# A change to a kernel

A Trainium2 kernel in raw Bass. Each change is traced through the code before it is run; then its result is given, and at the end why.

## The inputs

The reference program's inputs, by name, type and shape:

~~~text
L0_attn_x: float32 [1, 4096, 256]
L0_attn_in_ln_w: float32 [256]
L0_attn_in_ln_b: float32 [256]
L0_attn_q_ln_w: float32 [256]
L0_attn_q_ln_b: float32 [256]
L0_attn_k_ln_w: float32 [256]
L0_attn_k_ln_b: float32 [256]
L0_attn_out_ln_w: float32 [256]
L0_attn_out_ln_b: float32 [256]
L0_attn_W_in: float32 [256, 1024]
L0_attn_W_out: float32 [512, 256]
L0_attn_Wq: float32 [256, 512]
L0_attn_bq: float32 [512]
L0_attn_Wk: float32 [256, 512]
L0_attn_bk: float32 [512]
L0_attn_smear_factor: float32 [16]
L0_attn_log_scale: float32 [16]
L0_ffn_wqkv: float32 [2, 256, 1536]
L0_ffn_q_scale: float32 [2, 64]
L0_ffn_k_scale: float32 [2, 64]
L0_ffn_wo: float32 [2, 512, 256]
L0_ffn_ln_g: float32 [2, 256]
L0_ffn_ln_b: float32 [2, 256]
L0_ffn_w1: float32 [2, 256, 1364]
L0_ffn_b1: float32 [2, 1364]
L0_ffn_w2: float32 [2, 682, 256]
L0_ffn_b2: float32 [2, 256]
~~~

## The kernel

This version passes the check below. Parts that the changes do not touch are left out, as marked.

~~~python
from contextlib import ExitStack
import numpy as np
import concourse.bass as bass
from concourse import mybir
F32 = mybir.dt.float32
F32R = mybir.dt.float32r
ALU = mybir.AluOpType
ACT = mybir.ActivationFunctionType
AX_X = mybir.AxisListType.X
P = 128
D = 256
DC = D // P
TOKENS = 4096
NW = TOKENS // P
LAYERS = 2
NORM_ROWS = 10 * DC
UNITS = LAYERS * NW
EPS = 1e-5
MH, MD = 16, 32
ME = MH * MD
MG = ME // P
MR = P // MD
MV = MD + 1
H, HD = 8, 64
E = H * HD
HP = H // 2
QK_SCALE = 8.0
HID = int(D * 4 * 2 / 3)
HC = -(-HID // P)
HIDP = HC * P
TAIL = HID - (HC - 1) * P
ROWS = NORM_ROWS + LAYERS * 2 * HC
MASKED = -1e30
STEP_HEADS = {"a0": (0, 2), "a1": (1, 3), "b0": (4, 6), "b1": (5, 7)}
# ... lines 35 to 54 left out
    before = np.where(i >= j, f(0), f(MASKED)).astype(f)
# ... lines 56 to 62 left out
    at, n = {}, 0
    for name, a in parts.items():
        at[name] = (n, n + a.shape[1])
# ... lines 66 to 78 left out
    def __init__(self, k, c, low):
        self.k, self.c, self.low = k, c, low
        self.parity = c % 2
    def number(self):
        return 2 * self.k + self.c
    def back(self, d):
        return Unit(self.k, self.c - d, self.low - d)
    def exists(self):
        return self.low >= 0
    def turn(self):
        return self.k + self.c // 2
class Steps:
    def __init__(self, sem, names):
        self.sem, self.names, self.next = sem, names.split(), 0
    def done(self, name):
        assert self.names[self.next] == name, (self.names[self.next], name)
        self.next = (self.next + 1) % len(self.names)
        return self.sem
    def at(self, name, unit):
        return len(self.names) * unit.number() + self.names.index(name) + 1
def build(nc, x_d, in_w, in_b, q_w, q_b, k_w, k_b, out_w, out_b, W_in, W_out, Wq, bq, Wk, bk,
          smear, log_scale, wqkv, q_scale, k_scale, wo, ln_g, ln_b, w1, b1, w2, b2,
          table_d, rot_d, table_at, out_d):
    TW = table_d.shape[1]
    x2_d = nc.dram_tensor("x2_between_layers", [TOKENS, D], F32, kind="Internal").ap()
    s_d = nc.dram_tensor("s_between_passes", [TOKENS, D], F32, kind="Internal").ap()
    x_f = x_d.rearrange("a t d -> (a t) d")
    out_f = out_d.rearrange("a t d -> (a t) d")
    with ExitStack() as ctx:
        def sb(name, shape):
            return ctx.enter_context(nc.sbuf_tensor(name, shape, F32))
        def sb_halves(name, shape):
            with nc.sbuf_tensor(name + "_in", shape, F32) as loaded:
                pass
            return sb(name, shape), loaded
        def sem(name):
            return ctx.enter_context(nc.semaphore(name))
        table = sb("table", [P, TW])
        def tab(name):
            a, b = table_at[name]
            return table[:, a:b]
# ... lines 120 to 166 left out
        v_mix = sb("v_mix", [P, MH, MV])
# ... lines 168 to 172 left out
        k_dec = sb("k_dec", [P, ME])
# ... lines 174 to 193 left out
        kT = sb("kT", [P, 2, HP, 2, P])
# ... lines 195 to 218 left out
        bank = [ctx.enter_context(nc.psum_tensor(f"bank{i}", [P, 512], F32)) for i in range(8)]
        mix_bank = bank[0:2]
        proj_bank = bank[2]
        att_bank = bank[3:6]
        mlp_bank = bank[6:8]
        mix_pe = Steps(sem("mix_pe"), "xt q k v p qt kt kb s0 s1 s2 s3 o0 o1 st0 st1 gt wout")
        mix_act = Steps(sem("mix_act"), "xt exp tanh halo kt qt gt")
        mix_dve = Steps(sem("mix_dve"), "xl q k max p sum kscale kinv qeps v ksmear kdec "
                        "s0 s1 s2 s3 den0 rec0 o0 go0 den1 rec1 o1 go1 st0 st1 "
                        "ystat yaggr yvar")
# ... lines 229 to 233 left out
        proj_act = Steps(sem("proj_act"), "halo xt q k square v qt kt")
        proj_dve = Steps(sem("proj_dve"), "xl sqsum clip cos rot knorm ql kl")
        proj_pool = Steps(sem("proj_pool"), "table other inv")
        att_pe = Steps(sem("att_pe"), "sa0 sa1 sb0 sb1 ta0 ta1 pva tb0 tb1 pvb wo")
        att_act = Steps(sem("att_act"), "ea0 ea1 eb0 ta0 ta1 eb1 pva tb0 tb1 pvb")
# ... lines 239 to 241 left out
        mlp_pe = Steps(sem("mlp_pe"), "ht g0 a0 ga w2")
        mlp_act = Steps(sem("mlp_act"), "ht g0 ga")
        mlp_dve = Steps(sem("mlp_dve"), "stat aggr var hn a0 ga x2")
# ... lines 245 to 267 left out
        setup_dve = Steps(sem("setup_dve"), "cols spread bias rneg rcopy smear1 smear2 keep eps half mix_l "
                          "qkv_0 b1_0 w1_0 wo_0 qkv_1 wo_1 b1_1 w1_1")
        setup_pool = sem("setup_pool")
        SMALL_DMAS = 18 + 13
        MIX_W_DMAS = 4
        PADS = 3
        W1_DMAS = 2
        W2_DMAS = 2
        QKV_CUT = {0: 0, NW: 1}
        WO_CUT = {1: 0, NW + 1: 1}
        W1_FOLD = {1: 0, NW + 2: 1}
        POOL_SETUP = 5
        ONCE = Unit(0, 0, 0)
        block = ctx.enter_context(nc.Block())
        row = lambda u: bass.ds(u.number() * P, P)
        window = lambda u: u if u.low < NW else u.back(NW)
        layer = lambda u: 0 if u.low < NW else 1
        def halved(ap):
            return ap.bitcast(F32R)
# ... lines 287 to 299 left out
        def turn_bank(u, a):
            return proj_bank if u.low < NW else mix_bank[a]
        def norm_cols(n):
            return cols[:, n * DC:(n + 1) * DC]
        def streams(i):
            return (i if i.low < NW else None,
                    i if i.low < UNITS else None,
                    i.back(1) if 1 <= i.low < UNITS + 1 else None,
                    i.back(2) if 2 <= i.low < UNITS + 2 else None,
                    i.back(3) if i.low >= NW + 3 else None)
# ... lines 310 to 329 left out
            def everywhere(v):
                return v.unsqueeze(0).to_broadcast([P, v.shape[0]])
# ... lines 332 to 344 left out
            def load_wqkv(l):
                sp.dma_start(wqkv_in[:, 1, :, :], wqkv[l].rearrange("(c p) n -> p c n", p=P)).then_inc(wqkv_loaded, 16)
            def load_wo(l):
                sp.dma_start(wo_in[:, 1, :, :], wo[l].rearrange("(c p) n -> p c n", p=P)).then_inc(wo_loaded, 16)
            def load_w1(l):
                w1_v = w1[l].rearrange("(c p) (a n) -> p c a n", p=P, a=2)
                w1_t = w1_s[:, :, :].rearrange("p c (a n) -> p c a n", a=2)
                for a in range(2):
                    sp.dma_start(w1_t[:, :, a, 0:HID], w1_v[:, :, a, :]).then_inc(w1_loaded, 16)
            def load_w2(l):
                sp.dma_start(w2_s[:, 0:HC - 1, :],
                             w2[l][0:(HC - 1) * P, :].rearrange("(m p) n -> p m n", p=P)).then_inc(w2_loaded, 16)
                sp.dma_start(w2_s[0:TAIL, HC - 1, :], w2[l][(HC - 1) * P:HID, :]).then_inc(w2_loaded, 16)
            def load_b2(l):
                sp.dma_start(b2_s[:, :], everywhere(b2[l])).then_inc(b2_loaded, 16)
# ... lines 360 to 416 left out
                    sp.wait_ge(mlp_pe.sem, mlp_pe.at("ga", mlp_u))
# ... lines 418 to 453 left out
            def root(out, in_, w):
                return pool.tensor_tensor(out, in_, half_neg[:, 0:w], ALU.pow)
# ... lines 456 to 502 left out
                    pool.wait_ge(mix_act.sem, mix_act.at("kt", n))
# ... lines 504 to 540 left out
            def norm1(n):
                pool.wait_ge(norm_dve.sem, norm_dve.at("var", n))
                root(small_x[:, 1:2], small_x[:, 0:1], 1).then_inc(norm_pool.done("rstd"), 1)
            def norm2(n):
                pool.wait_ge(norm_dve.sem, norm_dve.at("var2", n))
                root(small_x[:, 3:4], small_x[:, 2:3], 1).then_inc(norm_pool.done("rstd2"), 1)
# ... lines 547 to 549 left out
            def copy(out, in_):
                return act.activation(out, in_, ACT.Copy)
# ... lines 552 to 562 left out
            def cut_qkv(l):
                act.wait_ge(wqkv_loaded, 16 * (l + 1))
                copy(halved(wqkv_s[:, 0, :, :]), wqkv_in[:, 1, :, :]).then_inc(setup_act.done(f"qkv_{l}"), 1)
            def cut_wo(l):
                act.wait_ge(wo_loaded, 16 * (l + 1))
                copy(halved(wo_s[:, 0, :, :]), wo_in[:, 1, :, :]).then_inc(setup_act.done(f"wo_{l}"), 1)
            def exps(step, a):
                s = list(STEP_HEADS).index(step)
                act.wait_ge(att_dve.sem, att_dve.at("m" + step, a))
                for j, h in enumerate(STEP_HEADS[step]):
                    c = 2 * s + j
                    ins = act.activation(prob[:, h, :], prob[:, h, :], ACT.Exp, bias=neg_max[:, c:c + 1],
                                         scale=QK_SCALE, accum_out=row_sum[:, c:c + 1])
                ins.then_inc(att_act.done("e" + step), 1)
            def turned(step, half, a, b):
                act.wait_ge(att_pe.sem, att_pe.at("t" + step, a))
                copy(pT[:, half, :, :], b[:, :].rearrange("p (b i) -> p b i", b=4))\
                    .then_inc(att_act.done("t" + step), 1)
# ... lines 581 to 610 left out
                    exps("b0", a)
# ... lines 612 to 615 left out
                    act.wait_ge(mlp_pe.sem, mlp_pe.at("ht", m))
# ... lines 617 to 628 left out
                    exps("b1", a)
# ... lines 630 to 638 left out
                    act.wait_ge(mlp_pe.sem, mlp_pe.at("g0", m))
# ... lines 640 to 648 left out
                    act.wait_ge(mix_pe.sem, mix_pe.at("kt", mix))
# ... lines 650 to 666 left out
                    act.wait_ge(mlp_pe.sem, mlp_pe.at("ga", m))
# ... lines 668 to 685 left out
                    act.wait_ge(proj_pe.sem, proj_pe.at("kt", proj))
# ... lines 687 to 697 left out
        def _(dve):
# ... lines 699 to 706 left out
            def pace():
                dve.memset(paced[:, :], 0.0)
            def norm1(n):
                p = n.parity
                dve.wait_ge(x_loaded[p], 16 * (n.turn() + 1))
                dve.bn_stats(stats_x[:, :], x_s[:, p, :]).then_inc(norm_dve.done("stat"), 1)
                dve.wait_ge(norm_dve.sem, norm_dve.at("stat", n))
                pace()
                dve.bn_aggr(mv_x[:, :], stats_x[:, :]).then_inc(norm_dve.done("aggr"), 1)
                dve.wait_ge(norm_dve.sem, norm_dve.at("aggr", n))
                dve.tensor_scalar(small_x[:, 0:1], mv_x[:, 1:2], EPS, None, ALU.add)\
                   .then_inc(norm_dve.done("var"), 1)
            def norm2(n):
                p = n.parity
                dve.wait_ge(norm_pool.sem, norm_pool.at("rstd", n))
                if n.back(2).exists():
                    dve.wait_ge(att_dve.sem, att_dve.at("x1", n.back(2)))
                dve.tensor_scalar(xn[:, p, :], x_s[:, p, :], mv_x[:, 0:1], small_x[:, 1:2],
                                  ALU.subtract, ALU.mult).then_inc(norm_dve.done("xn"), 1)
                dve.tensor_scalar(small_x[:, 2:3], mv_x[:, 1:2], small_x[:, 1:2], small_x[:, 1:2],
                                  ALU.mult, ALU.mult).then_inc(norm_dve.done("sq"), 1)
                dve.wait_ge(norm_dve.sem, norm_dve.at("sq", n))
                dve.tensor_scalar(small_x[:, 2:3], small_x[:, 2:3], EPS, None, ALU.add)\
                   .then_inc(norm_dve.done("var2"), 1)
            def norm3(n):
                p = n.parity
                dve.wait_ge(norm_pool.sem, norm_pool.at("rstd2", n))
                if n.back(1).exists():
                    dve.wait_ge(mix_pe.sem, mix_pe.at("xt", n.back(1)))
                dve.tensor_scalar(xh[:, :], xn[:, p, :], small_x[:, 3:4], None, ALU.mult)\
                   .then_inc(norm_dve.done("xh"), 1)
# ... lines 738 to 752 left out
            def weigh(step, a):
                s = list(STEP_HEADS).index(step)
                dve.wait_ge(att_act.sem, att_act.at("e" + step, a))
                dve.reciprocal(row_inv[:, 2 * s:2 * s + 2], row_sum[:, 2 * s:2 * s + 2])\
                   .then_inc(att_dve.done("r" + step), 1)
                dve.wait_ge(att_dve.sem, att_dve.at("r" + step, a))
                for j, h in enumerate(STEP_HEADS[step]):
                    c = 2 * s + j
                    ins = dve.tensor_scalar(prob[:, h, :], prob[:, h, :], row_inv[:, c:c + 1], None, ALU.mult)
                ins.then_inc(att_dve.done("n" + step), 1)
            def heads(ap):
                return ap.rearrange("p (h d) -> p h d", d=MD)
# ... lines 765 to 781 left out
            def state_add(mix, g):
                k = str(g // 2)
                b = mix_bank[g // 2][:, 0:2 * MR * MV].rearrange("p (g c) -> p g c", g=2)
                dve.wait_ge(mix_pe.sem, mix_pe.at("st" + k, mix))
                dve.wait_ge(mix_pool.sem, mix_pool.at("sdec", mix))
                for r in range(MR):
                    rows, cols = slice(r * MD, (r + 1) * MD), slice(r * MV, (r + 1) * MV)
                    ins = dve.tensor_tensor(state[rows, g:g + 2, cols], b[rows, :, cols],
                                            state[rows, g:g + 2, cols], ALU.add)
                ins.then_inc(mix_dve.done("st" + k), 1)
            def decay_scores(mix, r):
                b = mix_bank[r % 2][:, :].rearrange("p (g i) -> p g i", g=MG)
                dve.wait_ge(mix_pe.sem, mix_pe.at(f"s{r}", mix))
                dve.tensor_tensor(att[:, r, 0:MG // 2, :], b[:, 0:MG // 2, :], decay[:, r, :, :], ALU.mult)
                dve.tensor_tensor(att[:, r, MG // 2:MG, :], b[:, MG // 2:MG, :],
                                  causal.unsqueeze(1).to_broadcast([P, MG // 2, P]), ALU.mult)\
                   .then_inc(mix_dve.done(f"s{r}"), 1)
            def hidden_tail(m):
                bias = b1_s[layer(m)]
                dve.wait_ge(mlp_act.sem, mlp_act.at("ga", m))
                for j in range(4, HC):
                    ins = dve.scalar_tensor_tensor(hid[:, j, :], mlp_bank[0][:, (j - 2) * P:(j - 1) * P],
                                                   bias[:, j:j + 1], gel[:, j, :], ALU.add, ALU.mult)
                ins.then_inc(mlp_dve.done("ga"), 1)
            def first_norm():
                norm1(Unit(0, 0, 0))
                norm2(Unit(0, 0, 0))
                norm3(Unit(0, 0, 0))
# ... lines 810 to 837 left out
            def low(w, w_in, c, scale):
                return dve.scalar_tensor_tensor(halved(w[:, 1, c, :]), w_in[:, 1, c, :], norm_cols(scale)[:, c:c + 1],
                                                w[:, 0, c, :], ALU.mult, ALU.subtract)
# ... lines 841 to 845 left out
            def cut_qkv(l):
                dve.wait_ge(setup_act.sem, setup_act.at(f"qkv_{l}", ONCE))
                dve.tensor_tensor(halved(wqkv_s[:, 1, :, :]), wqkv_in[:, 1, :, :], wqkv_s[:, 0, :, :], ALU.subtract)\
                   .then_inc(setup_dve.done(f"qkv_{l}"), 1)
            def cut_wo(l):
                dve.wait_ge(setup_act.sem, setup_act.at(f"wo_{l}", ONCE))
                dve.tensor_tensor(halved(wo_s[:, 1, :, :]), wo_in[:, 1, :, :], wo_s[:, 0, :, :], ALU.subtract)\
                   .then_inc(setup_dve.done(f"wo_{l}"), 1)
            def low_out(a, first, name, steps):
                dve.wait_ge(att_act.sem, att_act.at(name, a))
                dve.tensor_tensor(halved(oT[:, 1, first:first + 2, :]),
                                  att_bank[0][:, 0:2 * P].rearrange("p (b i) -> p b i", b=2),
                                  oT[:, 0, first:first + 2, :], ALU.subtract).then_inc(att_dve.done(steps), 1)
            def low_turned(u, name, done, halves, b):
                dve.wait_ge(proj_act.sem, proj_act.at(name, u))
                dve.tensor_tensor(halved(halves[:, 1]), b[:, :].rearrange("p (g i) -> p g i", g=HP), halves[:, 0],
                                  ALU.subtract).then_inc(proj_dve.done(done), 1)
            def low_x(xt, b):
                return dve.tensor_tensor(halved(xt[:, 1, :, :]), b[:, 0:D].rearrange("p (c t) -> p c t", c=DC),
                                         xt[:, 0, :, :], ALU.subtract)
            def fold(l):
                at = NORM_ROWS + l * 2 * HC
                dve.wait_ge(setup_pe.sem, setup_pe.at(f"b1_{l}", ONCE))
                dve.tensor_tensor(b1_s[l][:, :], proj_bank[:, 0:2 * HC], cols[:, at:at + 2 * HC], ALU.add)\
                   .then_inc(setup_dve.done(f"b1_{l}"), 1)
                for c in range(DC):
                    ins = dve.tensor_scalar(w1_s[:, c, :], w1_s[:, c, :], norm_cols(6 + 2 * l)[:, c:c + 1],
                                            None, ALU.mult)
                ins.then_inc(setup_dve.done(f"w1_{l}"), 1)
            def body(i):
# ... lines 876 to 894 left out
                if m is not None:
# ... lines 896 to 902 left out
                    dve.tensor_scalar(small_h[:, 0:1], mv_h[:, 1:2], EPS, None, ALU.add)\
                       .then_inc(mlp_dve.done("var"), 1)
                if a is not None:
                    scores("a1", a, att_bank[1])
                if m is not None:
# ... lines 908 to 910 left out
                    dve.tensor_scalar(h_n[:, P:D], x1_shift[:, m.parity, :], mv_h[:, 0:1], small_h[:, 1:2],
                                      ALU.subtract, ALU.mult).then_inc(mlp_dve.done("hn"), 1)
                if a is not None:
                    scores("b0", a, att_bank[2])
                    weigh("a0", a)
                if mix is not None:
                    dve.wait_ge(mix_pe.sem, mix_pe.at("q", mix))
                    dve.tensor_tensor(qk[:, 0:ME], mix_bank[0][:, :], bias_mix[:, 2, :], ALU.add)\
                       .then_inc(mix_dve.done("q"), 1)
# ... lines 920 to 937 left out
                if mix is not None:
                    dve.wait_ge(mix_pe.sem, mix_pe.at("k", mix))
                    dve.tensor_tensor(qk[:, ME:2 * ME], mix_bank[1][:, :], bias_mix[:, 3, :], ALU.add)\
                       .then_inc(mix_dve.done("k"), 1)
                    dve.wait_ge(mix_dve.sem, mix_dve.at("k", mix))
                    dve.tensor_reduce(qk_max[:, :], heads(qk), AX_X, ALU.max).then_inc(mix_dve.done("max"), 1)
                if u is not None:
                    dve.wait_ge(proj_act.sem, proj_act.at("square", u))
                    dve.tensor_reduce(sq_sum[:, :], rot[:, :].rearrange("p (h d) -> p h d", d=HD), AX_X, ALU.add)\
                       .then_inc(proj_dve.done("sqsum"), 1)
                    dve.wait_ge(proj_dve.sem, proj_dve.at("sqsum", u))
                    dve.tensor_scalar(sq_clip[:, :], sq_sum[:, :], 1e-24, None, ALU.max)\
                       .then_inc(proj_dve.done("clip"), 1)
                if a is not None:
                    scores("b1", a, att_bank[2])
                if mix is not None:
                    dve.wait_ge(mix_pe.sem, mix_pe.at("p", mix))
                    dve.tensor_tensor(p_lin, mix_bank[1][:, :], bias_mix[:, 1, :], ALU.add)\
                       .then_inc(mix_dve.done("p"), 1)
                if mix is not None:
                    dve.wait_ge(mix_act.sem, mix_act.at("exp", mix))
                    dve.tensor_reduce(qk_sum[:, :], heads(qk), AX_X, ALU.add).then_inc(mix_dve.done("sum"), 1)
                    dve.wait_ge(mix_dve.sem, mix_dve.at("sum", mix))
                    dve.tensor_tensor(k_norm[:, :], qk_sum[:, MH:2 * MH], head_scale[:, :], ALU.mult)\
# ... lines 962 to 966 left out
                if mix is not None:
                    dve.wait_ge(mix_pe.sem, mix_pe.at("v", mix))
                    dve.tensor_tensor(v_mix[:, :, 0:MD], heads(mix_bank[0][:, :]), heads(bias_mix[:, 0, :]),
                                      ALU.add).then_inc(mix_dve.done("v"), 1)
                if a is not None:
                    weigh("b1", a)
                if u is not None:
                    four = lambda ap: ap.rearrange("p (a h d) -> p a h d", a=2, h=H)
                    dve.wait_ge(proj_pool.sem, proj_pool.at("table", u))
                    dve.tensor_tensor(four(rot[:, :]), four(raw[:, :]),
                                      rot_t[:, 0:2, :, :].rearrange("p a s f -> p a (s f)").unsqueeze(2)
                                      .to_broadcast([P, 2, H, HD]), ALU.mult).then_inc(proj_dve.done("cos"), 1)
                    dve.wait_ge(proj_pool.sem, proj_pool.at("other", u))
                    dve.wait_ge(proj_dve.sem, proj_dve.at("cos", u))
                    dve.tensor_tensor(rot[:, :], rot[:, :], rot_other[:, :], ALU.add)\
                       .then_inc(proj_dve.done("rot"), 1)
                if i.low in WO_CUT:
                    cut_wo(WO_CUT[i.low])
                if a is not None:
                    low_out(a, 0, "pva", "la")
                if mix is not None:
                    dve.wait_ge(mix_pool.sem, mix_pool.at("kkeep", mix))
                    for g in range(MG):
                        ins = dve.scalar_tensor_tensor(kT_mix[:, g, :], kT_raw[:, g, 0:P], smear_s[:, g:g + 1],
                                                       kT_mix[:, g, :], ALU.mult, ALU.add)
                    ins.then_inc(mix_dve.done("ksmear"), 1)
                if u is not None:
                    k_h = rot[:, E:2 * E].rearrange("p (h d) -> p h d", d=HD)
                    dve.wait_ge(proj_pool.sem, proj_pool.at("inv", u))
                    dve.wait_ge(proj_dve.sem, proj_dve.at("rot", u))
                    dve.tensor_tensor(k_h, k_h, inv_norm[:, u.parity, H:2 * H].unsqueeze(2).to_broadcast([P, H, HD]),
                                      ALU.mult).then_inc(proj_dve.done("knorm"), 1)
                if m is not None:
                    bias = b1_s[layer(m)]
                    dve.wait_ge(mlp_pe.sem, mlp_pe.at("a0", m))
                    dve.wait_ge(mlp_act.sem, mlp_act.at("g0", m))
                    for j in range(4):
                        ins = dve.scalar_tensor_tensor(hid[:, j, :], mlp_bank[1][:, j * P:(j + 1) * P],
                                                       bias[:, j:j + 1], gel[:, j, :], ALU.add, ALU.mult)
                    ins.then_inc(mlp_dve.done("a0"), 1)
                if m is not None and mix is None:
                    hidden_tail(m)
                if mix is not None:
                    dve.wait_ge(mix_pe.sem, mix_pe.at("kb", mix))
                    dve.tensor_tensor(heads(k_dec[:, :]), heads(mix_bank[1][:, :]),
                                      key_decay.unsqueeze(2).to_broadcast([P, MH, MD]), ALU.mult)\
                       .then_inc(mix_dve.done("kdec"), 1)
                if mix is not None:
                    decay_scores(mix, 0)
                if u is not None:
                    low_turned(u, "qt", "ql", qT, turn_bank(u, 0))
                if mix is not None:
                    decay_scores(mix, 1)
                if a is not None:
                    low_out(a, 2, "pvb", "lb")
                if mix is not None:
                    dve.wait_ge(mix_pool.sem, mix_pool.at("gate", mix))
                    for r in range(2, MR):
                        decay_scores(mix, r)
                if u is not None:
                    low_turned(u, "kt", "kl", kT[:, :, :, u.parity, :], turn_bank(u, 1))
                if m is not None and mix is not None:
                    hidden_tail(m)
                if nxt is not None:
                    norm1(nxt)
                if a is not None:
                    dve.wait_ge(att_pe.sem, att_pe.at("wo", a))
                    if layer(a) == 0:
                        res = xn
                    else:
                        res = x_res
                        dve.wait_ge(res_loaded[a.parity], 16 * (window(a).turn() + 1))
                    dve.tensor_tensor(x1[:, a.parity, :], att_bank[1][:, 0:D], res[:, a.parity, :], ALU.add)\
                       .then_inc(att_dve.done("x1"), 1)
# ... lines 1041 to 1043 left out
                    norm2(nxt)
                if mix is not None:
                    mix_read(mix, 2)
                if mix is not None:
                    state_add(mix, 0)
                if nxt is not None:
                    norm3(nxt)
                if mix is not None:
                    state_add(mix, 2)
                if m is not None:
                    dve.wait_ge(mlp_pe.sem, mlp_pe.at("w2", m))
                    dve.wait_ge(att_pool.sem, att_pool.at("x1b", m))
                    if layer(m) == 1:
                        dve.wait_ge(x2_stored, 16 * NW)
                    elif m.back(1).exists():
                        dve.wait_ge(x2_stored, 16 * m.number())
                    dve.tensor_tensor(x2[:, :], mlp_bank[1][:, 0:D], x1b[:, m.parity, :], ALU.add)\
                       .then_inc(mlp_dve.done("x2"), 1)
                if mix is not None:
                    b = mix_bank[1][:, 0:D]
                    dve.wait_ge(mix_pe.sem, mix_pe.at("wout", mix))
                    dve.bn_stats(stats_y[:, :], b).then_inc(mix_dve.done("ystat"), 1)
                    dve.wait_ge(mix_dve.sem, mix_dve.at("ystat", mix))
# ... lines 1067 to 1073 left out
        def _(pe):
            def mm(out, lhsT, rhs, first, last):
                return pe.matmul(out, lhsT, rhs, start=first, stop=last)
            def mm3(out, left, right, first, last):
                for n, (a, b) in enumerate(((1, 0), (0, 1), (0, 0))):
                    ins = pe.matmul(out, halved(left[:, a]), halved(right[:, b]), start=first and n == 0,
                                    stop=last and n == 2)
                return ins
            def transposes(out, parts):
                for j, part in enumerate(parts):
                    ins = pe.transpose(out[:, j * P:(j + 1) * P], part, ident)
                return ins
# ... lines 1086 to 1088 left out
            pe.transpose(bank[4][:, 0:ROWS], rows_in, ident[0:ROWS, 0:ROWS]).then_inc(setup_pe.done("cols"), 1)
            pe.wait_ge(setup_dve.sem, setup_dve.at("spread", ONCE))
            pe.wait_ge(mix_w_loaded, 16 * MIX_W_DMAS)
            for t in range(2):
                for c in range(DC):
                    ins = mm(bank[t][:, :], spread[:, 0, c, :], win_in[:, 1, c, t * ME:(t + 1) * ME], c == 0, c == DC - 1)
            ins.then_inc(setup_pe.done("vp"), 1)
            for n, (w, name) in enumerate(((wq_in, "q"), (wk_in, "k"))):
                for c in range(DC):
                    ins = mm(bank[2 + n][:, :], spread[:, 1 + n, c, :], w[:, 1, c, :], c == 0, c == DC - 1)
                ins.then_inc(setup_pe.done(name), 1)
            pe.wait_ge(setup_dve.sem, setup_dve.at("mix_l", ONCE))
            pe.wait_ge(setup_pool, POOL_SETUP)
            def fold(i, l):
                pe.wait_ge(w1_loaded, 16 * W1_DMAS * (l + 1))
                pe.wait_ge(proj_act.sem, proj_act.at("kt", i.back(1)))
                for j in range(2 * HC):
                    for c in range(DC):
                        ins = mm(proj_bank[:, j:j + 1], w1_s[:, c, j * P:(j + 1) * P],
                                 norm_cols(7 + 2 * l)[:, c:c + 1], c == 0, c == DC - 1)
                ins.then_inc(setup_pe.done(f"b1_{l}"), 1)
                pe.wait_ge(setup_dve.sem, setup_dve.at(f"b1_{l}", ONCE))
            def att_scores(step, a, b):
                for j, h in enumerate(STEP_HEADS[step]):
                    rows = slice(HD * (h % 2), HD * (h % 2) + HD)
                    ins = mm3(b[:, j * 2 * P:(j + 1) * 2 * P], qT[rows, :, h // 2, :],
                              kT[rows, :, h // 2, :, :].rearrange("p t s j -> p t (s j)"), True, True)
                ins.then_inc(att_pe.done("s" + step), 1)
            def att_turn(step, a, b):
                pe.wait_ge(att_dve.sem, att_dve.at("n" + step, a))
                parts = [prob[:, h, s * P:(s + 1) * P] for h in STEP_HEADS[step] for s in range(2)]
                transposes(b, parts).then_inc(att_pe.done("t" + step), 1)
            def att_values(half, a, b):
                for s in range(2):
                    for j, h in enumerate(STEP_HEADS[f"{half}{s}"]):
                        out = b[HD * (h % 2):HD * (h % 2) + HD, j * P:(j + 1) * P]
                        for slot in range(2):
                            ins = mm(out, v_loc[:, slot, h * HD:(h + 1) * HD], pT[:, s, 2 * j + slot, :],
                                     slot == 0, slot == 1)
                ins.then_inc(att_pe.done("pv" + half), 1)
            def mix_linear(mix, step, b, w, col):
                for c in range(DC):
                    ins = mm3(b[:, :], xhT[:, :, c, :], w[:, :, c, col:col + ME], c == 0, c == DC - 1)
                ins.then_inc(mix_pe.done(step), 1)
            def proj_linear(u, step, col):
                for c in range(DC):
                    ins = mm3(proj_bank[:, :], xT[:, :, c, 1 - c:1 - c + P], wqkv_s[:, :, c, col:col + E],
                              c == 0, c == DC - 1)
                ins.then_inc(proj_pe.done(step), 1)
            def hidden(m, b, at, first, count):
                for j in range(count):
                    for c in range(DC):
                        ins = mm(b[:, (at + j) * P:(at + j + 1) * P], w1_s[:, c, (first + j) * P:(first + j + 1) * P],
                                 hT_n[:, c, :], c == 0, c == DC - 1)
                return ins
            def out_projection(a):
                if window(a).low == 0:
                    pe.wait_ge(setup_dve.sem, setup_dve.at(f"wo_{layer(a)}", ONCE))
                pe.wait_ge(att_dve.sem, att_dve.at("lb", a))
                for g in range(HP):
                    ins = mm3(att_bank[1][:, 0:D], oT[:, :, g, :], wo_s[:, :, g, :], g == 0, g == HP - 1)
                ins.then_inc(att_pe.done("wo"), 1)
            def turn_q(u):
                if u.low < NW:
                    pe.wait_ge(proj_act.sem, proj_act.at("v", u))
                if u.low == NW:
                    pe.wait_ge(y_dve.sem, y_dve.at("yn", u.back(1)))
                pe.wait_ge(proj_dve.sem, proj_dve.at("rot", u))
                transposes(turn_bank(u, 0), [rot[:, g * P:(g + 1) * P] for g in range(HP)])\
                    .then_inc(proj_pe.done("qt"), 1)
            def turn_k(u):
                if u.low < NW:
                    pe.wait_ge(proj_dve.sem, proj_dve.at("ql", u))
                pe.wait_ge(proj_dve.sem, proj_dve.at("knorm", u))
                transposes(turn_bank(u, 1), [rot[:, E + g * P:E + (g + 1) * P] for g in range(HP)])\
                    .then_inc(proj_pe.done("kt"), 1)
            def mlp_out(m, first, last):
                if first == 0:
                    if window(m).low == 0:
                        pe.wait_ge(w2_loaded, 16 * W2_DMAS * (layer(m) + 1))
                    pe.wait_ge(mlp_dve.sem, mlp_dve.at("a0", m))
                if last > 4:
                    pe.wait_ge(mlp_dve.sem, mlp_dve.at("ga", m))
                for j in range(first, last):
                    ins = mm(mlp_bank[1][:, 0:D], hid[:, j, :], w2_s[:, j, :], j == 0, j == HC - 1)
                if last == HC:
                    ins.then_inc(mlp_pe.done("w2"), 1)
            def mix_scores(mix, r):
                steps, name = [(mix_act, "kt"), (mix_dve, "kdec"), (mix_dve, "s0"), (mix_dve, "s1")][r]
                pe.wait_ge(steps.sem, steps.at(name, mix))
                rows = slice(r * MD, (r + 1) * MD)
                for g in range(MG):
                    ins = mm(mix_bank[r % 2][:, g * P:(g + 1) * P], kT_mix[rows, g, :], qT_mix[rows, g, :],
                             True, True)
                ins.then_inc(mix_pe.done(f"s{r}"), 1)
            def mix_out(mix, k):
                for g in (2 * k, 2 * k + 1):
                    q_g = qT_dec[:, g, :] if g < MG // 2 else qT_mix[:, g, :]
                    at = (g % 2) * MR * MV
                    mm(mix_bank[k][:, at:at + MR * MV], q_g, state[:, g, :], True, False)
                    for r in range(MR):
                        ins = mm(mix_bank[k][:, at + r * MV:at + (r + 1) * MV], att[:, r, g, :],
                                 v_mix[:, g * MR + r, :], False, r == MR - 1)
                ins.then_inc(mix_pe.done(f"o{k}"), 1)
            def body(i):
                mix, u, a, m, f = streams(i)
                if i.low in W1_FOLD:
                    fold(i, W1_FOLD[i.low])
                if u is not None:
                    if layer(u) == 0:
                        pe.wait_ge(norm_dve.sem, norm_dve.at("xn", u))
                        src = xn
                    else:
                        pe.wait_ge(x_loaded[u.parity], 16 * (u.turn() + 1))
                        src = x_s
                    if u.back(1).exists():
                        if u.low <= NW:
                            pe.wait_ge(proj_dve.sem, proj_dve.at("kl", u.back(1)))
                        else:
                            pe.wait_ge(proj_act.sem, proj_act.at("v", u.back(1)))
                    transposes(proj_bank, [src[:, u.parity, c * P:(c + 1) * P] for c in range(DC)])\
                        .then_inc(proj_pe.done("xt"), 1)
                if mix is not None:
                    pe.wait_ge(norm_dve.sem, norm_dve.at("xh", mix))
                    if mix.back(1).exists():
                        pe.wait_ge(mix_act.sem, mix_act.at("gt", mix.back(1)))
                    transposes(mix_bank[0], [xh[:, c * P:(c + 1) * P] for c in range(DC)])\
                        .then_inc(mix_pe.done("xt"), 1)
                if a is not None:
                    pe.wait_ge(proj_dve.sem, proj_dve.at("kl", a))
                    if a.back(1).exists():
                        pe.wait_ge(att_dve.sem, att_dve.at("lb", a.back(1)))
                    att_scores("a0", a, att_bank[0])
                if a is not None:
                    if a.back(1).exists():
                        pe.wait_ge(att_dve.sem, att_dve.at("x1", a.back(1)))
                    att_scores("a1", a, att_bank[1])
                if u is not None:
                    if window(u).low == 0:
                        pe.wait_ge(setup_dve.sem, setup_dve.at(f"qkv_{layer(u)}", ONCE))
                    pe.wait_ge(proj_dve.sem, proj_dve.at("xl", u))
                    proj_linear(u, "q", 0)
                if a is not None:
                    if a.back(1).exists():
                        pe.wait_ge(att_act.sem, att_act.at("tb1", a.back(1)))
                    att_scores("b0", a, att_bank[2])
                if mix is not None:
                    pe.wait_ge(mix_dve.sem, mix_dve.at("xl", mix))
                    mix_linear(mix, "q", mix_bank[0], wq_s, 0)
                if u is not None:
                    pe.wait_ge(proj_act.sem, proj_act.at("q", u))
                    proj_linear(u, "k", E)
                if mix is not None:
                    if mix.back(1).exists():
                        pe.wait_ge(y_dve.sem, y_dve.at("yn", mix.back(1)))
                    mix_linear(mix, "k", mix_bank[1], wk_s, 0)
                if m is not None:
                    pe.wait_ge(mlp_dve.sem, mlp_dve.at("hn", m))
                    if m.back(1).exists():
                        pe.wait_ge(mlp_dve.sem, mlp_dve.at("x2", m.back(1)))
                    transposes(mlp_bank[1], [h_n[:, c * P:(c + 1) * P] for c in range(DC)])\
                        .then_inc(mlp_pe.done("ht"), 1)
                if a is not None:
                    pe.wait_ge(att_dve.sem, att_dve.at("sb0", a))
                    att_scores("b1", a, att_bank[2])
                if a is not None:
                    att_turn("a0", a, att_bank[0])
                if mix is not None:
                    pe.wait_ge(mix_dve.sem, mix_dve.at("q", mix))
                    mix_linear(mix, "v", mix_bank[0], win_s, 0)
                if a is not None:
                    att_turn("a1", a, att_bank[1])
                if mix is not None:
                    pe.wait_ge(mix_dve.sem, mix_dve.at("k", mix))
                    mix_linear(mix, "p", mix_bank[1], win_s, ME)
                if m is not None:
                    if window(m).low == 0:
                        pe.wait_ge(setup_dve.sem, setup_dve.at(f"w1_{layer(m)}", ONCE))
                    pe.wait_ge(mlp_act.sem, mlp_act.at("ht", m))
                    if m.back(1).exists():
                        pe.wait_ge(mlp_dve.sem, mlp_dve.at("ga", m.back(1)))
                    hidden(m, mlp_bank[0], 0, HC, 4).then_inc(mlp_pe.done("g0"), 1)
                if a is not None:
                    pe.wait_ge(att_act.sem, att_act.at("ta1", a))
                    pe.wait_ge(proj_act.sem, proj_act.at("v", a))
                    att_values("a", a, att_bank[0])
                if m is not None:
                    hidden(m, mlp_bank[1], 0, 0, 4).then_inc(mlp_pe.done("a0"), 1)
                if mix is not None:
                    pe.wait_ge(mix_act.sem, mix_act.at("exp", mix))
                    pe.wait_ge(mix_dve.sem, mix_dve.at("p", mix))
                    transposes(mix_bank[1], [qk[:, g * P:(g + 1) * P] for g in range(MG)])\
                        .then_inc(mix_pe.done("qt"), 1)
                if mix is not None:
                    pe.wait_ge(mix_pool.sem, mix_pool.at("kn", mix))
                    pe.wait_ge(mix_dve.sem, mix_dve.at("v", mix))
                    transposes(mix_bank[0], [qk[:, ME + g * P:ME + (g + 1) * P] for g in range(MG)])\
                        .then_inc(mix_pe.done("kt"), 1)
                if a is not None:
                    att_turn("b0", a, att_bank[1])
                if u is not None and mix is None:
                    pe.wait_ge(proj_act.sem, proj_act.at("k", u))
                    proj_linear(u, "v", 2 * E)
                if a is not None:
                    att_turn("b1", a, att_bank[2])
                if m is not None:
                    pe.wait_ge(mlp_act.sem, mlp_act.at("g0", m))
                    hidden(m, mlp_bank[0], 0, HC + 4, 2)
                    hidden(m, mlp_bank[0], 2, 4, 2).then_inc(mlp_pe.done("ga"), 1)
                if u is not None and mix is not None:
                    pe.wait_ge(proj_act.sem, proj_act.at("k", u))
                    proj_linear(u, "v", 2 * E)
                if a is not None:
                    pe.wait_ge(att_act.sem, att_act.at("tb1", a))
                    pe.wait_ge(att_dve.sem, att_dve.at("la", a))
                    att_values("b", a, att_bank[0])
                if mix is not None:
                    pe.wait_ge(mix_dve.sem, mix_dve.at("ksmear", mix))
                    pe.wait_ge(mix_act.sem, mix_act.at("qt", mix))
                    transposes(mix_bank[1], [kT_mix[:, g, :] for g in range(MG)]).then_inc(mix_pe.done("kb"), 1)
                if mix is not None:
                    mix_scores(mix, 0)
                if u is not None:
                    turn_q(u)
                if m is not None and mix is None:
                    mlp_out(m, 0, 4)
                if mix is not None:
                    mix_scores(mix, 1)
                if u is not None and mix is None:
                    turn_k(u)
                if mix is not None:
                    for r in range(MR // 2, MR):
                        mix_scores(mix, r)
                if u is not None and mix is not None:
                    turn_k(u)
                if a is not None:
                    out_projection(a)
                if mix is not None:
                    pe.wait_ge(mix_pool.sem, mix_pool.at("qdec", mix))
                    if mix.back(1).exists():
                        pe.wait_ge(mix_dve.sem, mix_dve.at("st1", mix.back(1)))
                    pe.wait_ge(mix_dve.sem, mix_dve.at("s3", mix))
                    mix_out(mix, 0)
                if m is not None and mix is not None:
                    mlp_out(m, 0, 3)
                if mix is not None:
                    mix_out(mix, 1)
                if m is not None and mix is not None:
                    mlp_out(m, 3, 4)
                if mix is not None:
                    for k in range(2):
                        pe.wait_ge(mix_dve.sem, mix_dve.at(f"o{k}", mix))
                        for g in (2 * k, 2 * k + 1):
                            at = (g % 2) * MR * MV
                            ins = mm(mix_bank[k][:, at:at + MR * MV], k_dec[:, g * P:(g + 1) * P],
                                     v_mix[:, g * MR:(g + 1) * MR, :].rearrange("p h d -> p (h d)"), True, True)
                        ins.then_inc(mix_pe.done(f"st{k}"), 1)
                if m is not None:
                    mlp_out(m, 4, 5)
                if mix is not None:
                    pe.wait_ge(mix_dve.sem, mix_dve.at("st0", mix))
                    pe.wait_ge(mix_dve.sem, mix_dve.at("go1", mix))
                    transposes(mix_bank[0], [go[:, g * P:(g + 1) * P] for g in range(MG)])\
                        .then_inc(mix_pe.done("gt"), 1)
                if m is not None:
                    mlp_out(m, 5, HC)
                if mix is not None:
                    pe.wait_ge(mix_act.sem, mix_act.at("gt", mix))
                    pe.wait_ge(mix_dve.sem, mix_dve.at("st1", mix))
                    for g in range(MG):
                        ins = mm(mix_bank[1][:, 0:D], goT[:, g, :], wout_s[:, g, :], g == 0, g == MG - 1)
                    ins.then_inc(mix_pe.done("wout"), 1)
            iterations(pe, body)
_INS = ["x", "in_ln_w", "in_ln_b", "q_ln_w", "q_ln_b", "k_ln_w", "k_ln_b", "out_ln_w", "out_ln_b",
        "W_in", "W_out", "Wq", "bq", "Wk", "bk", "smear_factor", "log_scale"]
_FFN = ["wqkv", "q_scale", "k_scale", "wo", "ln_g", "ln_b", "w1", "b1", "w2", "b2"]
def kernel(**inputs):
# ... lines 1366 to 1372 left out
    for name, a in named:
        a = np.ascontiguousarray(inputs[name] if a is None else a)
        arrays[f"in_{name}"] = a
        args.append(nc.dram_tensor(f"in_{name}", a.shape, mybir.dt.from_np(a.dtype), kind="ExternalInput").ap())
    out = nc.dram_tensor("out_0", [1, TOKENS, D], F32, kind="ExternalOutput").ap()
# ... lines 1378 to 1381 left out
~~~

## The check

Each version is built for the chip and then run in the instruction-level simulator with its race detector on. The run must end, and the outputs must be finite and agree with the reference within bounds. A version can fail by a data race, a semaphore race, a deadlock, NaN or inf, wrong values, a read of memory that it has not written, or a refusal by the build. The simulator fills memory that was never written with NaN and refuses most reads of bytes that still belong to an earlier tile.

## Change 1, to the kernel above

~~~diff
--- before.py
+++ after.py
@@ -1013,18 +1013,18 @@
                        .then_inc(mix_dve.done("kdec"), 1)
                 if mix is not None:
                     decay_scores(mix, 0)
+                if mix is not None:
+                    decay_scores(mix, 1)
                 if u is not None:
                     low_turned(u, "qt", "ql", qT, turn_bank(u, 0))
-                if mix is not None:
-                    decay_scores(mix, 1)
+                if u is not None and mix is None:
+                    low_turned(u, "kt", "kl", kT[:, :, :, u.parity, :], turn_bank(u, 1))
                 if a is not None:
                     low_out(a, 2, "pvb", "lb")
                 if mix is not None:
                     dve.wait_ge(mix_pool.sem, mix_pool.at("gate", mix))
                     for r in range(2, MR):
                         decay_scores(mix, r)
-                if u is not None:
-                    low_turned(u, "kt", "kl", kT[:, :, :, u.parity, :], turn_bank(u, 1))
                 if m is not None and mix is not None:
                     hidden_tail(m)
                 if nxt is not None:
@@ -1050,6 +1050,8 @@
                     norm3(nxt)
                 if mix is not None:
                     state_add(mix, 2)
+                if u is not None and mix is not None:
+                    low_turned(u, "kt", "kl", kT[:, :, :, u.parity, :], turn_bank(u, 1))
                 if m is not None:
                     dve.wait_ge(mlp_pe.sem, mlp_pe.at("w2", m))
                     dve.wait_ge(att_pool.sem, att_pool.at("x1b", m))
@@ -1162,6 +1164,20 @@
                 pe.wait_ge(proj_dve.sem, proj_dve.at("knorm", u))
                 transposes(turn_bank(u, 1), [rot[:, E + g * P:E + (g + 1) * P] for g in range(HP)])\
                     .then_inc(proj_pe.done("kt"), 1)
+            def first_gates(m):
+                if window(m).low == 0:
+                    pe.wait_ge(setup_dve.sem, setup_dve.at(f"w1_{layer(m)}", ONCE))
+                pe.wait_ge(mlp_act.sem, mlp_act.at("ht", m))
+                if m.back(1).exists():
+                    pe.wait_ge(mlp_dve.sem, mlp_dve.at("ga", m.back(1)))
+                hidden(m, mlp_bank[0], 0, HC, 4).then_inc(mlp_pe.done("g0"), 1)
+            def state_sum(mix, k):
+                pe.wait_ge(mix_dve.sem, mix_dve.at(f"o{k}", mix))
+                for g in (2 * k, 2 * k + 1):
+                    at = (g % 2) * MR * MV
+                    ins = mm(mix_bank[k][:, at:at + MR * MV], k_dec[:, g * P:(g + 1) * P],
+                             v_mix[:, g * MR:(g + 1) * MR, :].rearrange("p h d -> p (h d)"), True, True)
+                ins.then_inc(mix_pe.done(f"st{k}"), 1)
             def mlp_out(m, first, last):
                 if first == 0:
                     if window(m).low == 0:
@@ -1223,15 +1239,15 @@
                     if a.back(1).exists():
                         pe.wait_ge(att_dve.sem, att_dve.at("x1", a.back(1)))
                     att_scores("a1", a, att_bank[1])
+                if a is not None:
+                    if a.back(1).exists():
+                        pe.wait_ge(att_act.sem, att_act.at("tb1", a.back(1)))
+                    att_scores("b0", a, att_bank[2])
                 if u is not None:
                     if window(u).low == 0:
                         pe.wait_ge(setup_dve.sem, setup_dve.at(f"qkv_{layer(u)}", ONCE))
                     pe.wait_ge(proj_dve.sem, proj_dve.at("xl", u))
                     proj_linear(u, "q", 0)
-                if a is not None:
-                    if a.back(1).exists():
-                        pe.wait_ge(att_act.sem, att_act.at("tb1", a.back(1)))
-                    att_scores("b0", a, att_bank[2])
                 if mix is not None:
                     pe.wait_ge(mix_dve.sem, mix_dve.at("xl", mix))
                     mix_linear(mix, "q", mix_bank[0], wq_s, 0)
@@ -1256,18 +1272,15 @@
                 if mix is not None:
                     pe.wait_ge(mix_dve.sem, mix_dve.at("q", mix))
                     mix_linear(mix, "v", mix_bank[0], win_s, 0)
+                if m is not None and mix is None:
+                    first_gates(m)
                 if a is not None:
                     att_turn("a1", a, att_bank[1])
                 if mix is not None:
                     pe.wait_ge(mix_dve.sem, mix_dve.at("k", mix))
                     mix_linear(mix, "p", mix_bank[1], win_s, ME)
-                if m is not None:
-                    if window(m).low == 0:
-                        pe.wait_ge(setup_dve.sem, setup_dve.at(f"w1_{layer(m)}", ONCE))
-                    pe.wait_ge(mlp_act.sem, mlp_act.at("ht", m))
-                    if m.back(1).exists():
-                        pe.wait_ge(mlp_dve.sem, mlp_dve.at("ga", m.back(1)))
-                    hidden(m, mlp_bank[0], 0, HC, 4).then_inc(mlp_pe.done("g0"), 1)
+                if m is not None and mix is not None:
+                    first_gates(m)
                 if a is not None:
                     pe.wait_ge(att_act.sem, att_act.at("ta1", a))
                     pe.wait_ge(proj_act.sem, proj_act.at("v", a))
@@ -1279,18 +1292,18 @@
                     pe.wait_ge(mix_dve.sem, mix_dve.at("p", mix))
                     transposes(mix_bank[1], [qk[:, g * P:(g + 1) * P] for g in range(MG)])\
                         .then_inc(mix_pe.done("qt"), 1)
+                if a is not None:
+                    att_turn("b0", a, att_bank[1])
+                if u is not None and mix is None:
+                    pe.wait_ge(proj_act.sem, proj_act.at("k", u))
+                    proj_linear(u, "v", 2 * E)
+                if a is not None:
+                    att_turn("b1", a, att_bank[2])
                 if mix is not None:
                     pe.wait_ge(mix_pool.sem, mix_pool.at("kn", mix))
                     pe.wait_ge(mix_dve.sem, mix_dve.at("v", mix))
                     transposes(mix_bank[0], [qk[:, ME + g * P:ME + (g + 1) * P] for g in range(MG)])\
                         .then_inc(mix_pe.done("kt"), 1)
-                if a is not None:
-                    att_turn("b0", a, att_bank[1])
-                if u is not None and mix is None:
-                    pe.wait_ge(proj_act.sem, proj_act.at("k", u))
-                    proj_linear(u, "v", 2 * E)
-                if a is not None:
-                    att_turn("b1", a, att_bank[2])
                 if m is not None:
                     pe.wait_ge(mlp_act.sem, mlp_act.at("g0", m))
                     hidden(m, mlp_bank[0], 0, HC + 4, 2)
@@ -1319,8 +1332,6 @@
                 if mix is not None:
                     for r in range(MR // 2, MR):
                         mix_scores(mix, r)
-                if u is not None and mix is not None:
-                    turn_k(u)
                 if a is not None:
                     out_projection(a)
                 if mix is not None:
@@ -1336,15 +1347,11 @@
                 if m is not None and mix is not None:
                     mlp_out(m, 3, 4)
                 if mix is not None:
-                    for k in range(2):
-                        pe.wait_ge(mix_dve.sem, mix_dve.at(f"o{k}", mix))
-                        for g in (2 * k, 2 * k + 1):
-                            at = (g % 2) * MR * MV
-                            ins = mm(mix_bank[k][:, at:at + MR * MV], k_dec[:, g * P:(g + 1) * P],
-                                     v_mix[:, g * MR:(g + 1) * MR, :].rearrange("p h d -> p (h d)"), True, True)
-                        ins.then_inc(mix_pe.done(f"st{k}"), 1)
+                    state_sum(mix, 0)
                 if m is not None:
                     mlp_out(m, 4, 5)
+                if mix is not None:
+                    state_sum(mix, 1)
                 if mix is not None:
                     pe.wait_ge(mix_dve.sem, mix_dve.at("st0", mix))
                     pe.wait_ge(mix_dve.sem, mix_dve.at("go1", mix))
@@ -1352,6 +1359,8 @@
                         .then_inc(mix_pe.done("gt"), 1)
                 if m is not None:
                     mlp_out(m, 5, HC)
+                if u is not None and mix is not None:
+                    turn_k(u)
                 if mix is not None:
                     pe.wait_ge(mix_act.sem, mix_act.at("gt", mix))
                     pe.wait_ge(mix_dve.sem, mix_dve.at("st1", mix))
~~~

### Trace

1. The hunks, in order.
 - DVE: `decay_scores(mix, 1)` moves ahead of `ql`. It touches mix_bank[1], att, `s1`.
 - DVE: without `mix`, `kl` moves ahead of `lb`. With `mix`, `kl` leaves its place before `hidden_tail` and lands after `state_add(mix, 2)`. It touches turn_bank, kT, proj_dve.
 - PE: new helpers `first_gates` and `state_sum` hold old code with its waits.
 - PE: `b0` scores (att_bank[2]) move ahead of `proj_linear(u, "q", 0)` (proj_bank).
 - PE: without `mix`, the gates (mlp_bank[0]) move ahead of `att_turn("a1")`.
 - PE: `att_turn("b0")` and `att_turn("b1")` move ahead of the mix `kt` transposes, as does projection `v` without `mix`.
 - PE: with `mix`, `turn_k(u)` moves from before `out_projection` to after `mlp_out(m, 5, HC)`.
 - PE: `state_sum(mix, 1)` moves after `mlp_out(m, 4, 5)`.

2. Do the `done` sequences still match? mix_dve has `kdec s0 s1 s2 s3`, and `s1` stays between `s0` and `s2`. proj_dve still runs `ql` then `kl`. att_pe has `sa0 sa1 sb0 sb1 ta0 ta1 pva tb0 tb1 pvb wo`; neither `sb0` nor `tb0 tb1` passes another name. mix_pe keeps `qt kt kb` and `st0 st1 gt wout`. mlp_pe keeps `ht g0 a0 ga w2`. proj_pe keeps `v qt kt`. The assertion holds on the printed lines, and no wait target changes number.

3. Can the earlier `s1` on DVE block `ql`? It waits for mix_pe `s1`. PE issues that after `turn_q(u)`, whose waits are proj_act `v` and proj_dve `rot`; `rot` comes earlier on DVE. `mix_scores(mix, 1)` waits for `kdec`, also earlier. Nothing there waits for `ql`, so no cycle forms.

4. Can PE `b0` ahead of projection `q` block? Its wait is `att_act.at("tb1", a.back(1))`, a step of the previous body. `b1` still waits for `sb0` before rewriting att_bank[2]. No added operand appears and the bank's previous reader is covered by `tb1`.

5. The gates move ahead of `a1` only when `mix is None`. They wait for mlp_act `ht`; ACT waits for mlp_pe `ht` after `exps("b0", a)`, while printed `eb1` comes later. The gates do not need `ta1` by any printed line. The wait on mlp_dve `ga` of the previous unit travels with the helper, so mlp_bank[0] is protected as before. ACT's lines between the two places are left out.

6. `att_turn("b1")` before mix `kt`: it needs `nb1`, made by `weigh("b1", a)` from `eb1`. ACT issues `exps("b1", a)` before its wait for mix_pe `kt`, so that wait cannot hold `eb1` back. `att_turn("b0")` writes att_bank[1], whose previous reader `ta1` was waited for before `att_values("a")`. `b1` writes att_bank[2] after `nb1`, which follows that head pair's scores leaving the bank. No printed dependency needs mix `kt` first.

7. `state_sum(mix, 1)` after `mlp_out(m, 4, 5)`: the MLP part waits for mlp_dve `ga`, and `hidden_tail` stands before both `state_add` calls on DVE. `st1` needs `o1`, still waited for inside the helper, so mix_bank[1] is not rewritten before its read. That reordering closes.

8. Does the late `turn_k` form a cycle? Its waits are `ql` and `knorm`, both earlier than `kl` on DVE. DVE's new `kl` position follows `state_add(mix, 2)`, whose `st1` matmuls PE issues before `turn_k`. DVE's later `x2` needs `w2`, also issued before. PE then waits for mix_act `gt`; its transposes precede `turn_k`, so either order of `gt` and projection `kt` on ACT is satisfiable here. `out_projection` now precedes `turn_k` and needs `lb`, thus ACT `pvb`; the ACT line that places `pvb` against `kt` is left out. No cycle is shown.

9. Without `mix`, `kl` precedes `lb`. `turn_k` is issued before `out_projection` and waits for `knorm`, not `lb`. At u=32 (NW) the bank is mix_bank[1], and `turn_q` has already waited for `yn` of unit 31. This half closes as far as PE and DVE show.

10. Who protects proj_bank after the late `kl`? With `mix`, u.low is below NW, so `turn_bank(u, 1)` is proj_bank. Both ACT's high copy and DVE's subtraction read it. The normal next writer is the `xt` transpose, and for u.low <= NW it waits for `proj_dve.at("kl", u.back(1))`. At u=1 that value is 8*0+7+1 = 8, the `kl` of unit 0. That writer is safe.

11. Is `xt` really the first writer at i=1? `W1_FOLD = {1: 0, NW + 2: 1}`, and PE's `body` calls `fold(i, W1_FOLD[i.low])` before `xt`. The fold writes `proj_bank[:, j:j + 1]` for j = 0 to 2*HC-1. HID = 682, so HC = 6 and columns 0 to 11 are written across 128 partitions.
 Its waits are `w1_loaded` at 32 and `proj_act.at("kt", i.back(1))` = 8. Neither names proj_dve `kl`.

12. What does DVE do at that moment? `low_turned(u, "kt", "kl", ...)` for unit 0 waits for that same proj_act value 8, then reads all 512 columns of proj_bank. ACT's increment therefore releases both the DVE read and the PE fold. Same bank, all quadrants, overlapping columns.

13. Does another wait order them through PE's earlier stream? The last PE waits in body 0 are `mix_act.at("gt", mix)` and `mix_dve.at("st1", mix)` before `wout`. In the old DVE order `kl` preceded `state_add(mix, 2)`, so `st1` implied that the earlier `kl` read was over. In the new order `kl` follows `state_add(mix, 2)`: `st1` says nothing about it. At i=0, `m` and `a` are None, so their waits supply nothing. DVE's later `ystat` waits for PE `wout`, the reverse direction. `w1_loaded` is a DMA count; SP's call site for it is left out, but the printed loader takes nothing from `kl`.
 The Trainium skill's PSUM page says that two engines touching one bank and quadrant together raise a collision, and asks for a semaphore guard by bank. No such guard remains.

14. Does the second fold repeat this? At i=34 (NW+2), unit 33 turned in mix_bank[1], so its `kl` does not read proj_bank. The fold's wait on ACT `kt` also follows that unit's `v` work on ACT. Only the first fold is exposed.

15. Weighing: the orders in steps 3 to 9 close on printed waits, except for ACT placements that cannot be seen. The missing edge of steps 11 to 13 exists on every run: PE's fold of layer 0 against DVE's `kl` read of unit 0 in proj_bank. Wrong `b1` or kT values could follow from it, but the race detector should meet the unordered pair first. The forecast is a data race in PSUM.

Verdict before the run: it fails with a data race (chance of passing: 6 in 100).

### Result

The version failed with a data race.

~~~text
PsumBankConflict: PSUM bank conflict (core 0): PE WRITE(bank2) and the earlier DVE READ(bank2) both use PSUM bank 2, partitions 0-31, and nothing orders them: the earlier instruction is DVE instruction #88 and engine PE is only synchronized with DVE instructions through #87.
Prior Instruction I-2651 : DVE TensorTensor wait:S[proj_act]>=8 out=[dt.float32r@kT_set+1024:[[2048, 128], [256, 4], [1, 128]]] in=[dt.float32@bank2_set:[[512, 128], [1, 512]], dt.float32@kT_set:[[2048, 128], [256, 4], [1, 128]]] op=AluOpType.subtract  update:S[proj_dve]++1
Current Instruction I-5569 :  PE Matmult wait:S[proj_act]>=8 out=[dt.float32@bank2_set:[[512, 128], [1, 1]]] in=[dt.float32@cols_set+14:[[44, 128], [1, 1]], dt.float32@w1_s_set:[[3072, 128], [1, 128]]] start_tensor_calc=True stop_tensor_calc=False tile_size=(128, 128) tile_position=(0, 0) 
~~~

## Trying a fix

Step 13 found it. DVE #88 (I-2651) is unit 0's `kl` reading bank2; I-5569 is the first `fold` matmul writing it. Both wait for proj_act >= 8. The fold must wait for `kl` itself, which follows ACT's `kt`; a wait there keeps the moved order.

~~~diff
--- before.py
+++ after.py
@@ -1104,5 +1104,5 @@
             def fold(i, l):
                 pe.wait_ge(w1_loaded, 16 * W1_DMAS * (l + 1))
-                pe.wait_ge(proj_act.sem, proj_act.at("kt", i.back(1)))
+                pe.wait_ge(proj_dve.sem, proj_dve.at("kl", i.back(1)))
                 for j in range(2 * HC):
                     for c in range(DC):
~~~

The fold now waits for proj_dve 8, or 272 at the second fold. `kl` itself waits for ACT's `kt`, so both readers are covered, as for `xt`. That step belongs to the previous DVE body and needs nothing from the fold, so no cycle appears. The remaining risk is a later conflict the first one hid, or an unseen ACT order of `pvb` and `kt` that blocks `out_projection`. Passing is likely. Chance of passing: 85 in 100.

The patched version passed the check.

The run confirms that waiting for unit 0's `kl` closes the conflict and that the moved orders pass with it; the patched version was not run on a chip. It cures the fault. At the second fold it asks for more than proj_bank needs, since `kl` of unit 33 reads mix_bank[1], but it adds no order. In body 33 there is no `mix`, so DVE runs `kl` before `lb`, and PE has already waited for that `lb` in `out_projection`. The blocked order of `pvb` and `kt` that the forecast feared did not appear.

## Why change 1 failed

The deciding rule: a writer of a PSUM bank must be ordered after the read itself; the event that releases the read does not do that. It follows from the code's waits and the message. Before the change, PE's `st1` wait before `wout` supplied the order. A chip is exposed too: the Trainium skill's PSUM page says that such a collision raises an error and spoils reads.

The trace in hindsight. The decisive work is steps 11 to 13, whose deciding points hold against the code and the message. Steps 5 and 8 leave ACT placements open because lines are left out. The patched version keeps the new orders and passes, so this check found no cycle there. Step 13 left SP's call site for `w1_loaded` open; the message shows that it supplied no edge. Step 14's point that only the first fold is exposed rests on the printed banks and waits. The patched run did not test it alone, because the patched line serves both folds.

To carry over. When a read of a PSUM bank moves later past an instruction whose semaphore another engine waits for, list every later writer of that bank, rare ones such as a one-time fold included. Check that each writer is ordered after the read itself, for instance by a wait for it or for a later compute instruction of the reading engine, as `st1` was before the change, or through another engine that has waited for it, as `kl` does for ACT's `kt`. A wait for the event that starts the read is not enough.
